# A change to a kernel

A Trainium2 kernel in Tile for eight cores. Each change is traced through the code before it is run; then its result is given, and at the end why.

## The inputs

From the reference program:

~~~python
kernel_name = 'mk_xattn_ffn_d2_seqx_r4_316195'
~~~

The reference program's inputs, by name, type and shape, before any split over the cores:

~~~text
x: bfloat16 [16, 112, 256]
ctx_1024: bfloat16 [16, 375, 256]
L0_xattn_Wq: bfloat16 [256, 256]
L0_xattn_bq: bfloat16 [256]
L0_xattn_Wk: bfloat16 [256, 256]
L0_xattn_bk: bfloat16 [256]
L0_xattn_Wv: bfloat16 [256, 256]
L0_xattn_bv: bfloat16 [256]
L0_xattn_Wo: bfloat16 [256, 256]
L0_xattn_bo: bfloat16 [256]
L0_ffn_classifier_weight: bfloat16 [40, 256]
L0_ffn_e_score_correction_bias: bfloat16 [40]
L0_ffn_gate_up_proj: bfloat16 [40, 256, 256]
L0_ffn_down_proj: bfloat16 [32, 256, 128]
L1_xattn_Wq: bfloat16 [256, 256]
L1_xattn_bq: bfloat16 [256]
L1_xattn_Wk: bfloat16 [256, 256]
L1_xattn_bk: bfloat16 [256]
L1_xattn_Wv: bfloat16 [256, 256]
L1_xattn_bv: bfloat16 [256]
L1_xattn_Wp: bfloat16 [256, 256]
L1_xattn_bp: bfloat16 [256]
L1_ffn_w_gate: bfloat16 [704, 256]
L1_ffn_w_up: bfloat16 [704, 256]
L1_ffn_w_down: bfloat16 [256, 704]
~~~

## The kernel

This version passes the check below.

~~~python
from concourse import bass, mybir
AF = mybir.ActivationFunctionType
OP = mybir.AluOpType
AX = mybir.AxisListType
BF = mybir.dt.bfloat16
F16 = mybir.dt.float16
F32 = mybir.dt.float32
F32R = mybir.dt.float32r
I32 = mybir.dt.int32
NT = 112
H = 256
NC = 384
NE = 32
FF = 704
MAGIC = 4194304.0
TIE = 1.0 + 2.0 ** -21
SHIFT = (2.0, 16.0)
def input_shard_spec():
    s = ("core_a", "core_b", "hbm")
    return {"x": (s, None, None), "ctx_1024": (s, None, None)}
def kernel(tc, ins, outs):
    nc = tc.nc
    V, S, G, T = nc.vector, nc.scalar, nc.gpsimd, nc.tensor
    out = outs[0]
    with (
        tc.sbuf_pool(name="cst", bufs=1) as cst,
        tc.sbuf_pool(name="wk", bufs=2) as wk,
        tc.sbuf_pool(name="wk3", bufs=2) as wk3,
        tc.tile_pool(name="ps_s", bufs=6, space=bass.MemoryType.PSUM) as ps_s,
        tc.tile_pool(name="ps_o", bufs=2, space=bass.MemoryType.PSUM) as ps_o,
    ):
        def ps(pool, dt=F32):
            n = 512 if dt in (F32, F32R) else 1024
            return pool.tile([128, n], dt, tag="t", name="ps")
        x_in = []
        for b in range(2):
            t = cst.tile([NT, H], BF, name=f"xin{b}")
            nc.scalar.dma_start(out=t[:], in_=ins["x"][b])
            x_in.append(t)
        ctxT = cst.tile([128, 2, 2, NC], BF, name="ctxT")
        def ld_ctx(b):
            c = ins["ctx_1024"][b]
            nc.sync.dma_start_transpose(out=ctxT[:, :, b, 0:368], in_=c[0:368, :])
            nc.sync.dma_start_transpose(out=ctxT[:, :, b, 368:384], in_=c[359:375, :])
        wqT, wkT, woT = {}, {}, {}
        wvT = cst.tile([128, 2, 512], BF, name="wvT")
        def ld_w(dst, name):
            nc.sync.dma_start_transpose(out=dst, in_=ins[name][:, :])
        for L in range(2):
            wqT[L] = cst.tile([128, 2, H], BF, name=f"wqT{L}")
            wkT[L] = cst.tile([128, 2, H], BF, name=f"wkT{L}")
            woT[L] = cst.tile([128, 2, H], BF, name=f"woT{L}")
        p0, p1 = "L0_xattn_", "L1_xattn_"
        wnat = {}
        for n in (p0 + "Wk", p0 + "Wq", p0 + "Wv", p1 + "Wv", p0 + "Wo"):
            t = cst.tile([128, 2, H], BF, name="n_" + n)
            nc.scalar.dma_start(out=t[:], in_=ins[n].rearrange("(a p) h -> p a h", p=128))
            wnat[n] = t
        ld_ctx(0)
        ld_ctx(1)
        wcn = cst.tile([40, H], BF, name="wcn")
        nc.scalar.dma_start(out=wcn[:], in_=ins["L0_ffn_classifier_weight"][:, :])
        wcT = cst.tile([128, 2, 40], BF, name="wcT")
        gu = ins["L0_ffn_gate_up_proj"].rearrange("e i h -> (e i) h")
        dn = ins["L0_ffn_down_proj"].rearrange("e h i -> (e h) i")
        wgu, wdn = [], []
        for g in range(8):
            t = cst.tile([128, 2, 1024], BF, name=f"wgu{g}")
            nc.sync.dma_start_transpose(out=t[:], in_=gu[g * 1024:(g + 1) * 1024, :])
            wgu.append(t)
            t = cst.tile([128, 1, 1024], BF, name=f"wdn{g}")
            nc.sync.dma_start_transpose(out=t[:], in_=dn[g * 1024:(g + 1) * 1024, :])
            wdn.append(t)
            if g == 1:
                ld_w(wkT[1][:], p1 + "Wk")
                ld_w(wqT[1][:], p1 + "Wq")
                ld_w(woT[1][:], p1 + "Wp")
        brow = cst.tile([128, 7, H], BF, name="brow")
        G.memset(brow[:], 0.0)
        for i, n in enumerate((p0 + "bq", p0 + "bv", p1 + "bv", p0 + "bo", p1 + "bq", p1 + "bp")):
            G.dma_start(out=brow[0:1, i, :], in_=ins[n].rearrange("(o h) -> o h", o=1))
        BQ, BV, BO = (0, 4), 1, (3, 5)
        ebias = cst.tile([NT, 40], BF, name="ebias")
        G.dma_start(
            out=ebias[:],
            in_=ins["L0_ffn_e_score_correction_bias"].rearrange("(o h) -> o h", o=1).broadcast_to([NT, 40]),
        )
        fw_g = cst.tile([128, 6, H], BF, name="fw_g")
        fw_u = cst.tile([128, 6, H], BF, name="fw_u")
        fw_d = cst.tile([128, 2, 768], BF, name="fw_d")
        G.memset(fw_d[:, :, FF:768], 0.0)
        for t, n in ((fw_g, "L1_ffn_w_gate"), (fw_u, "L1_ffn_w_up")):
            G.memset(t[:, 5, :], 0.0)
            w = ins[n]
            G.dma_start(out=t[:, 0:5, :], in_=w[0:640, :].rearrange("(a p) h -> p a h", p=128))
            G.dma_start(out=t[0:64, 5, :], in_=w[640:704, :])
        G.dma_start(out=fw_d[:, :, 0:FF], in_=ins["L1_ffn_w_down"].rearrange("(a p) h -> p a h", p=128))
        onesf = cst.tile([128, 128], F32, name="onesf")
        G.memset(onesf[:], 1.0)
        identf = cst.tile([128, 128], F32, name="identf")
        G.affine_select(out=identf[:], in_=onesf[:], compare_op=OP.is_equal, fill=0.0, base=0,
                        pattern=[[-1, 128]], channel_multiplier=1)
        ident = cst.tile([128, 128], F16, name="ident")
        V.tensor_copy(out=ident[:], in_=identf[:])
        identb = cst.tile([128, 128], BF, name="identb")
        V.tensor_copy(out=identb[:], in_=identf[:])
        ones = cst.tile([128, 128], BF, name="ones")
        V.memset(ones[:], 1.0)
        mhalf = cst.tile([128, 1], F32, name="mhalf")
        V.memset(mhalf[:], -0.5)
        ma = cst.tile([128, 1], F32, name="ma")
        mb = cst.tile([128, 1], F32, name="mb")
        cmask = cst.tile([128, 1], F32, name="cmask")
        G.affine_select(out=ma[:], in_=onesf[:, 0:1], compare_op=OP.is_ge, fill=0.0, base=111,
                        pattern=[[0, 1]], channel_multiplier=-1)
        G.affine_select(out=mb[:], in_=onesf[:, 0:1], compare_op=OP.is_ge, fill=0.0, base=-121,
                        pattern=[[0, 1]], channel_multiplier=1)
        V.tensor_tensor(out=cmask[:], in0=ma[:], in1=mb[:], op=OP.add)
        pidx = cst.tile([128, 1], I32, name="pidx")
        G.iota(pidx[:], pattern=[[0, 1]], base=0, channel_multiplier=1)
        pand = cst.tile([128, 1], I32, name="pand")
        V.tensor_single_scalar(out=pand[:], in_=pidx[:], scalar=16, op=OP.bitwise_and)
        pf = cst.tile([128, 1], F32, name="pf")
        V.tensor_copy(out=pf[:], in_=pand[:])
        qmask = cst.tile([128, 2, 2], F32, name="qmask")
        for L, sc in ((0, 0.25), (1, -0.25)):
            V.tensor_scalar(out=qmask[:, L, 1:2], in0=pf[:], scalar1=sc / 16.0, scalar2=None, op0=OP.mult)
            V.tensor_scalar(out=qmask[:, L, 0:1], in0=pf[:], scalar1=-sc / 16.0, scalar2=sc, op0=OP.mult, op1=OP.add)
        selc = cst.tile([128, 32], F32, name="selc")
        G.tensor_tensor(out=selc[:], in0=identf[:, 0:32], in1=identf[:, 32:64], op=OP.add)
        sel = cst.tile([128, 32], F16, name="sel")
        G.tensor_copy(out=sel[:], in_=selc[:])
        kT = {}
        vt = {}
        e_t = {}
        for L in range(2):
            for b in range(2):
                kT[L, b] = cst.tile([128, 2, NC], F32R if L == 0 else F16, name=f"kT{L}{b}")
                v = cst.tile([128, 3, 16, 17], F16, name=f"v{L}{b}")
                V.memset(v[:, 0:2, :, 16:17], 1.0)
                V.tensor_copy(out=v[:, 2, :, 16], in_=cmask[:].broadcast_to([128, 16]))
                vt[L, b] = v
        for b in range(2):
            t = cst.tile([128, 2, 12 * 224 + 16], BF, name=f"e{b}")
            G.memset(t[:, :, 12 * 224:], 0.0)
            e_t[b] = t
        whl = [cst.tile([NT, 128], F16, name=f"whl{b}") for b in range(2)]
        for b in range(2):
            V.memset(whl[b][:, 64:128], 0.0)
        def layernorm(x, b, hl):
            st = wk.tile([NT, 6], F32, name="st")
            mv = wk.tile([NT, 2], F32, name="mv")
            rs = wk.tile([NT, 2], F32, name="rs")
            V.bn_stats(out=st[:], in_=x[:])
            V.bn_aggr(out=mv[:], in_=st[:])
            V.tensor_scalar(out=rs[:, 0:1], in0=mv[:, 1:2], scalar1=1e-5, scalar2=None, op0=OP.add)
            G.tensor_tensor(out=rs[:, 1:2], in0=rs[:, 0:1], in1=mhalf[:NT, :], op=OP.pow)
            xn = wk.tile([NT, H], F32, name="xn")
            xh = wk.tile([NT, 2, H], F16, name="xh")
            def norm(o):
                V.tensor_scalar(out=o, in0=x[:], scalar1=mv[:, 0:1], scalar2=rs[:, 1:2],
                                op0=OP.subtract, op1=OP.mult)
            if hl:
                norm(xh[:, 0, :])
            norm(xn[:])
            if hl:
                V.tensor_tensor(out=xh[:, 1, :], in0=xn[:], in1=xh[:, 0, :], op=OP.subtract)
            return xn, xh
        def transposed(src, dt=F16, nb=4, dst=None, cols=NT):
            p = ps(ps_s, dt)
            for i in range(nb):
                T.transpose(p[:, i * NT:(i + 1) * NT], src[:, i * 128:(i + 1) * 128],
                            (ident if dt == F16 else identb)[:NT, :NT])
            V.tensor_copy(out=dst[:, 0:nb * NT], in_=p[:, 0:nb * NT])
        def pe_w(name, dst, eng):
            p = ps(ps_s, BF)
            pv = p[:, 0:512].rearrange("p (k r) -> p k r", k=2)
            for k in range(2):
                for a in range(2):
                    T.transpose(pv[:, k, a * 128:(a + 1) * 128], wnat[name][:, a, k * 128:(k + 1) * 128], identb[:])
            eng(out=dst, in_=pv)
        def pe_wc():
            p = ps(ps_s, BF)
            for k in range(2):
                T.transpose(p[:, k * 40:(k + 1) * 40], wcn[:, k * 128:(k + 1) * 128], identb[:40, :40])
            V.tensor_copy(out=wcT[:].rearrange("p k e -> p (k e)"), in_=p[:, 0:80])
        def kv_proj(L, b):
            for m in range(2):
                p = ps(ps_s)
                for k in range(2):
                    T.matmul(p[:, :NC], wkT[L][:, k, m * 128:(m + 1) * 128], ctxT[:, k, b, :],
                             start=k == 0, stop=k == 1)
                S.copy(out=kT[L, b][:, m, :], in_=p[:, :NC])
                yield
        def v_proj(b):
            for blk in range(3):
                p = ps(ps_s)
                for k in range(2):
                    T.matmul(p[:], ctxT[:, k, b, blk * 128:(blk + 1) * 128], wvT[:, k, :],
                             start=k == 0, stop=False)
                T.matmul(p[:], ones[:], brow[:, BV:BV + 2, :].rearrange("p a h -> p (a h)"), start=False, stop=True)
                for L in range(2):
                    src = p[:, L * 256:(L + 1) * 256].rearrange("p (h d) -> p h d", d=16)
                    if blk == 2:
                        S.activation(out=vt[L, b][:, blk, :, 0:16], in_=src, func=AF.Copy, scale=cmask[:])
                    else:
                        V.tensor_copy(out=vt[L, b][:, blk, :, 0:16], in_=src)
                yield
        def attention(L, b, x, x_new):
            xn, xh = layernorm(x, b, True)
            xT = wk.tile([128, 4 * NT], F16, name="xT")
            transposed(xh[:].rearrange("p a h -> p (a h)"), dst=xT)
            qp = wk.tile([128, 2, 2, NT], F32R if L == 0 else F16, name=f"qp{L}")
            pq = ps(ps_s)
            for m in range(2):
                o = pq[:, m * NT:(m + 1) * NT]
                for i in range(4):
                    T.matmul(o, wqT[L][:, i % 2, m * 128:(m + 1) * 128], xT[:, i * NT:(i + 1) * NT],
                             start=i == 0, stop=False)
                T.matmul(o, brow[:, BQ[L], m * 128:(m + 1) * 128], ones[:, :NT], start=False, stop=True)
            for m in range(2):
                V.tensor_tensor(out=qp[:, m], in0=pq[:, m * NT:(m + 1) * NT].unsqueeze(1).broadcast_to([128, 2, NT]),
                                in1=qmask[:, L, :].unsqueeze(2).broadcast_to([128, 2, NT]), op=OP.mult)
            yield
            e = e_t[b][:].bitcast(F16) if L == 0 else e_t[b][:]
            ev = [e[:, m, 0:12 * 224].rearrange("p (j k c) -> p j k c", j=4, k=3) for m in range(2)]
            po = ps(ps_o)
            for m in range(2):
                for ks in ((0, 1), (2,)):
                    sp = [ps(ps_s) for _ in range(4)]
                    for i, k in enumerate(ks):
                        for j in range(4):
                            T.matmul(sp[j][:, i * 224:(i + 1) * 224],
                                     kT[L, b][32 * j:32 * j + 32, m, k * 128:(k + 1) * 128],
                                     qp[32 * j:32 * j + 32, m].rearrange("p a c -> p (a c)"),
                                     start=True, stop=True, tile_position=(32 * j, 0))
                    for j in range(4):
                        n = len(ks)
                        S.activation(out=ev[m][:, j, ks[0]:ks[0] + n, :],
                                     in_=sp[j][:, 0:n * 224].rearrange("p (k c) -> p k c", c=224),
                                     func=AF.Exp, bias=-SHIFT[L])
                    yield
                for h in range(8):
                    j, par = h // 2, h % 2
                    hd = m * 8 + h
                    for k in range(3):
                        off = (j * 3 + k) * 224 + par * NT
                        T.matmul(po[:, hd * 17:(hd + 1) * 17], e[:, m, off:off + 128], vt[L, b][:, k, hd, :],
                                 start=k == 0, stop=k == 2)
                yield
            pov = po[:NT, 0:272].rearrange("p (h d) -> p h d", d=17)
            rz = wk.tile([NT, 16], F32, name="rz")
            V.reciprocal(out=rz[:], in_=pov[:, :, 16])
            on = wk.tile([NT, H], F32, name="on")
            oh = wk.tile([NT, 2, H], F16, name="oh")
            V.tensor_tensor(out=on[:].rearrange("p (h d) -> p h d", d=16), in0=pov[:, :, 0:16],
                            in1=rz[:].unsqueeze(2).broadcast_to([NT, 16, 16]), op=OP.mult)
            S.copy(out=oh[:, 0, :], in_=on[:])
            V.tensor_tensor(out=oh[:, 1, :], in0=on[:], in1=oh[:, 0, :], op=OP.subtract)
            oT = wk.tile([128, 4 * NT], F16, name="oT")
            transposed(oh[:].rearrange("p a h -> p (a h)"), dst=oT)
            pw = ps(ps_s)
            for i in range(4):
                T.matmul(pw[:NT, :H], oT[:, i * NT:(i + 1) * NT], woT[L][:, i % 2, :], start=i == 0, stop=False)
            T.matmul(pw[:NT, :H], ones[:, :NT], brow[:, BO[L], :], start=False, stop=True)
            V.tensor_tensor(out=x_new[:], in0=pw[:NT, :H], in1=x[:], op=OP.add)
            yield
        def moe(b, x, x_new):
            xn, xh = layernorm(x, b, True)
            xT = wk.tile([128, 4 * NT], F16, name="mxT")
            transposed(xh[:].rearrange("p a h -> p (a h)"), dst=xT)
            pl = ps(ps_s)
            for i in range(4):
                T.matmul(pl[:NT, :40], xT[:, i * NT:(i + 1) * NT], wcT[:, i % 2, :], start=i == 0, stop=i == 3)
            lg = wk.tile([NT, 40], F32, name="lg")
            V.tensor_copy(out=lg[:], in_=pl[:NT, 0:40])
            sm = wk.tile([NT, 8], F32, name="sm")
            V.tensor_reduce(out=sm[:, 0:1], in_=lg[:], axis=AX.X, op=OP.max, negate=True)
            ex = wk.tile([NT, 40], F32, name="ex")
            S.activation(out=ex[:], in_=lg[:], func=AF.Exp, bias=sm[:, 0:1], accum_out=sm[:, 1:2])
            V.reciprocal(out=sm[:, 2:3], in_=sm[:, 1:2])
            bs = wk.tile([NT, 40], F32, name="bs")
            V.scalar_tensor_tensor(out=bs[:], in0=ex[:], scalar=sm[:, 2:3], in1=ebias[:], op0=OP.mult, op1=OP.add)
            m8 = wk.tile([NT, 8], F32, name="m8")
            V.max(out=m8[:], in_=bs[:])
            V.memset(m8[:, 6:8], -3e38)
            mr = wk.tile([NT, 40], F32, name="mr")
            V.match_replace(out=mr[:], in_to_replace=m8[:], in_values=bs[:], imm_value=-1e30)
            V.tensor_tensor(out=mr[:], in0=mr[:], in1=bs[:], op=OP.is_lt)
            V.tensor_scalar(out=ex[:], in0=ex[:], scalar1=sm[:, 2:3], scalar2=2.5, op0=OP.mult, op1=OP.mult)
            w = wk.tile([NT, 40], F32, name="w")
            V.tensor_tensor(out=w[:], in0=ex[:], in1=mr[:], op=OP.mult)
            V.tensor_copy(out=whl[b][:, 0:32], in_=w[:, 0:32])
            V.tensor_tensor(out=whl[b][:, 32:64], in0=w[:, 0:32], in1=whl[b][:, 0:32], op=OP.subtract)
            V.tensor_reduce(out=sm[:, 3:4], in_=w[:, 32:40], axis=AX.X, op=OP.add)
            pt = ps(ps_s, F16)
            T.transpose(pt[:, :NT], whl[b][:], ident[:NT, :NT])
            wT = wk.tile([128, NT], F16, name="wT")
            V.tensor_copy(out=wT[:], in_=pt[:, :NT])
            base = wk.tile([NT, H], F32, name="base")
            V.scalar_tensor_tensor(out=base[:], in0=xn[:], scalar=sm[:, 3:4], in1=x[:], op0=OP.mult, op1=OP.add)
            yield
            acc = ps(ps_o)
            pend = None
            def down(g, hh, hl):
                for e in range(4):
                    for i, t in enumerate((hh, hl)):
                        T.matmul(acc[:NT, :H], t[:, e * NT:(e + 1) * NT], wdn[g][:, 0, e * 256:(e + 1) * 256],
                                 start=g == 0 and e == 0 and i == 0, stop=g == 7 and e == 3 and i == 1)
            for g in range(8):
                pg, pu, pw = ps(ps_s), ps(ps_s), ps(ps_s)
                for u, p in ((0, pg), (1, pu)):
                    for e in range(4):
                        c = e * 256 + u * 128
                        for i in range(4):
                            T.matmul(p[:, e * NT:(e + 1) * NT], wgu[g][:, i % 2, c:c + 128],
                                     xT[:, i * NT:(i + 1) * NT], start=i == 0, stop=i == 3)
                for e in range(4):
                    T.matmul(pw[:, e * NT:(e + 1) * NT], sel[:, g * 4 + e:g * 4 + e + 1].broadcast_to([128, 128]), wT[:], start=True, stop=True)
                n = 4 * NT
                wb = wk3.tile([128, n], F32, name="wb")
                S.copy(out=wb[:], in_=pw[:, :n])
                sg = wk3.tile([128, n], F32, name="sg")
                S.activation(out=sg[:], in_=pg[:, :n], func=AF.Tanh, scale=0.5)
                t1 = wk3.tile([128, n], F32, name="t1")
                V.scalar_tensor_tensor(out=t1[:], in0=sg[:], scalar=1.0, in1=pu[:, :n], op0=OP.add, op1=OP.mult)
                G.tensor_tensor(out=wb[:], in0=t1[:], in1=wb[:], op=OP.mult)
                h = wk3.tile([128, n], F32, name="h")
                V.scalar_tensor_tensor(out=h[:], in0=wb[:], scalar=0.5, in1=pg[:, :n], op0=OP.mult, op1=OP.mult)
                hh = wk3.tile([128, n], F16, name="hh")
                S.copy(out=hh[:], in_=h[:])
                hl = wk3.tile([128, n], F16, name="hl")
                V.tensor_tensor(out=hl[:], in0=h[:], in1=hh[:], op=OP.subtract)
                if pend:
                    down(*pend)
                pend = (g, hh, hl)
                yield
            down(*pend)
            V.tensor_tensor(out=x_new[:], in0=acc[:NT, :H], in1=base[:], op=OP.add)
            yield
        def fq(src, dst, P, nb, pool, M):
            n = nb * 16
            def b3(t):
                return t.rearrange("p (a c) -> p a c", c=16)
            am = pool.tile([P, nb], F32, name="fq_am")
            V.tensor_reduce(out=am[:], in_=b3(src), axis=AX.X, op=OP.max, apply_absolute_value=True)
            sc = pool.tile([P, nb], F32, name="fq_sc")
            V.tensor_scalar(out=sc[:], in0=am[:], scalar1=TIE / 6.0, scalar2=1e-12, op0=OP.mult, op1=OP.max)
            iv = pool.tile([P, nb], F32, name="fq_iv")
            V.reciprocal(out=iv[:], in_=sc[:])
            y = pool.tile([P, n], F32, name="fq_y")
            M.tensor_tensor(out=b3(y[:]), in0=b3(src), in1=iv[:].unsqueeze(2).broadcast_to([P, nb, 16]), op=OP.mult)
            u = pool.tile([P, n], F32, name="fq_u")
            S.activation(out=u[:], in_=y[:], func=AF.Abs, scale=MAGIC)
            V.scalar_tensor_tensor(out=y[:], in0=u[:], scalar=1.25 * MAGIC, in1=y[:], op0=OP.max, op1=OP.add)
            V.scalar_tensor_tensor(out=y[:], in0=u[:], scalar=1.25 * MAGIC, in1=y[:], op0=OP.max, op1=OP.subtract)
            V.tensor_scalar(out=sc[:], in0=am[:], scalar1=-1.0 / 6.0, scalar2=-1e-12, op0=OP.mult, op1=OP.min)
            M.tensor_tensor(out=b3(dst), in0=b3(y[:]), in1=sc[:].unsqueeze(2).broadcast_to([P, nb, 16]), op=OP.mult)
        fgT = cst.tile([128, 2, 768], F16, name="fgT")
        fuT = cst.tile([128, 2, 768], F16, name="fuT")
        fdT = cst.tile([128, 6, H], BF, name="fdT")
        def ffn_weights():
            for t, dT in ((fw_g, fgT), (fw_u, fuT)):
                q = t[:].bitcast(F16)
                for a in range(0, 6, 2):
                    fq(t[:, a:a + 2, :].rearrange("p a h -> p (a h)"), q[:, a:a + 2, :].rearrange("p a h -> p (a h)"),
                       128, 32, wk, G)
                    for i in (a, a + 1):
                        nc.sync.dma_start_transpose(out=dT[:, :, i * 128:(i + 1) * 128], in_=q[:, i, :])
                    yield
            q = fw_d
            for a in range(2):
                for c in range(2):
                    fq(fw_d[:, a, c * 352:(c + 1) * 352], q[:, a, c * 352:(c + 1) * 352], 128, 22, wk, G)
                nc.sync.dma_start_transpose(out=fdT[:, :, a * 128:(a + 1) * 128], in_=q[:, a, :])
                yield
        mine = cst.tile([NT, 2, H], BF, name="mine")
        def ffn(b, x):
            xn, _ = layernorm(x, b, False)
            xq = wk.tile([NT, H], F16, name="xq")
            fq(xn[:], xq[:], NT, 16, wk, V)
            xT = wk.tile([128, 2 * NT], F16, name="fxT")
            transposed(xq[:], nb=2, dst=xT)
            yield
            pp = []
            for wT_ in (fgT, fuT):
                for c in range(2):
                    p = ps(ps_s)
                    for k in range(2):
                        T.matmul(p[:NT, :352], xT[:, k * NT:(k + 1) * NT], wT_[:, k, c * 352:(c + 1) * 352],
                                 start=k == 0, stop=k == 1)
                    pp.append(p)
            hq = wk.tile([NT, 768], BF, name="hq")
            V.memset(hq[:, FF:768], 0.0)
            for c in range(2):
                sg = wk.tile([NT, 352], F32, name="fsg")
                S.activation(out=sg[:], in_=pp[c][:NT, :352], func=AF.Tanh, scale=0.5)
                h = wk.tile([NT, 352], F32, name="fh")
                V.scalar_tensor_tensor(out=sg[:], in0=sg[:], scalar=1.0, in1=pp[2 + c][:NT, :352],
                                       op0=OP.add, op1=OP.mult)
                V.scalar_tensor_tensor(out=h[:], in0=sg[:], scalar=0.5, in1=pp[c][:NT, :352],
                                       op0=OP.mult, op1=OP.mult)
                fq(h[:], hq[:, c * 352:(c + 1) * 352], NT, 22, wk, V)
            yield
            hT = wk.tile([128, 6 * NT], BF, name="hT")
            transposed(hq[:], dt=BF, nb=6, dst=hT)
            pd = ps(ps_s)
            for k in range(6):
                T.matmul(pd[:NT, :H], hT[:, k * NT:(k + 1) * NT], fdT[:, k, :], start=k == 0, stop=k == 5)
            V.tensor_tensor(out=mine[:, b, :], in0=pd[:NT, :H], in1=x[:], op=OP.add)
            yield
        def run(*gens):
            gens = list(gens)
            while gens:
                for g in list(gens):
                    try:
                        next(g)
                    except StopIteration:
                        gens.remove(g)
        xs = {(i, b): cst.tile([NT, H], F32, name=f"x{i}{b}") for i in range(1, 4) for b in range(2)}
        pe_w(p0 + "Wk", wkT[0][:], V.tensor_copy)
        pe_w(p0 + "Wq", wqT[0][:], S.copy)
        run(kv_proj(0, 0))
        pe_w(p0 + "Wv", wvT[:, :, 0:256], V.tensor_copy)
        pe_w(p1 + "Wv", wvT[:, :, 256:512], S.copy)
        run(v_proj(0))
        pe_w(p0 + "Wo", woT[0][:], V.tensor_copy)
        run(attention(0, 0, x_in[0], xs[1, 0]))
        run(kv_proj(0, 1))
        run(v_proj(1))
        pe_wc()
        run(attention(0, 1, x_in[1], xs[1, 1]), moe(0, xs[1, 0], xs[2, 0]))
        run(kv_proj(1, 0), kv_proj(1, 1))
        run(attention(1, 0, xs[2, 0], xs[3, 0]), moe(1, xs[1, 1], xs[2, 1]))
        run(ffn_weights())
        run(attention(1, 1, xs[2, 1], xs[3, 1]), ffn(0, xs[3, 0]))
        run(ffn(1, xs[3, 1]))
        every = cst.tile([NT, 8, 2 * H], BF, name="every")
        with tc.collective(replica_groups=[list(range(8))], shared_outs=[every[:]], sems=1) as cc:
            (recv,) = cc.sems
            cc.remote_dma_broadcast_einops(every[:], mine[:].rearrange("p a h -> p (a h)"), remote_sem=recv,
                                           repeat="R p f -> S p R f")
            cc.wait_inc(recv, 16, acquire=[every[:]])
        ov = out.rearrange("(r b) t h -> t r b h", b=2)
        ev = every[:].rearrange("p r (b h) -> p r b h", b=2)
        nc.sync.dma_start(out=ov, in_=ev)
~~~

## The check

Each version is built for the chip and then run in the instruction-level simulator with its race detector on. The run must end, and the outputs must be finite and agree with the reference within bounds. A version can fail by a data race, a semaphore race, a deadlock, NaN or inf, wrong values, a read of memory that it has not written, or a refusal by the build. The simulator fills memory that was never written with NaN and refuses most reads of bytes that still belong to an earlier tile. Tile gives a tile its slot at its first write; tiles of one tag take their slots in the order in which the code first writes them, while other ready work may be reordered; a deadlock over slots is found when the kernel is built.

## Change 1, to the kernel above

~~~diff
--- before.py
+++ after.py
@@ -26,12 +26,48 @@
         tc.sbuf_pool(name="cst", bufs=1) as cst,
         tc.sbuf_pool(name="wk", bufs=2) as wk,
         tc.sbuf_pool(name="wk3", bufs=2) as wk3,
-        tc.tile_pool(name="ps_s", bufs=6, space=bass.MemoryType.PSUM) as ps_s,
-        tc.tile_pool(name="ps_o", bufs=2, space=bass.MemoryType.PSUM) as ps_o,
+        tc.tile_pool(name="ps_s", bufs=2, space=bass.MemoryType.PSUM) as ps_s,
+        tc.tile_pool(name="ps_o", bufs=1, space=bass.MemoryType.PSUM) as ps_o,
+        tc.tile_pool(name="ps_g", bufs=3, space=bass.MemoryType.PSUM) as ps_g,
+        tc.tile_pool(name="ps_w", bufs=1, space=bass.MemoryType.PSUM) as ps_w,
+        tc.tile_pool(name="ps_a", bufs=1, space=bass.MemoryType.PSUM) as ps_a,
     ):
         def ps(pool, dt=F32):
             n = 512 if dt in (F32, F32R) else 1024
             return pool.tile([128, n], dt, tag="t", name="ps")
+        onesf = cst.tile([128, 128], F32, name="onesf")
+        G.memset(onesf[:], 1.0)
+        identf = cst.tile([128, 128], F32, name="identf")
+        G.affine_select(out=identf[:], in_=onesf[:], compare_op=OP.is_equal, fill=0.0, base=0,
+                        pattern=[[-1, 128]], channel_multiplier=1)
+        ident = cst.tile([128, 128], F16, name="ident")
+        V.tensor_copy(out=ident[:], in_=identf[:])
+        identb = cst.tile([128, 128], BF, name="identb")
+        V.tensor_copy(out=identb[:], in_=identf[:])
+        mhalf = cst.tile([128, 1], F32, name="mhalf")
+        V.memset(mhalf[:], -0.5)
+        ma = cst.tile([128, 1], F32, name="ma")
+        mb = cst.tile([128, 1], F32, name="mb")
+        cmask = cst.tile([128, 1], F32, name="cmask")
+        G.affine_select(out=ma[:], in_=onesf[:, 0:1], compare_op=OP.is_ge, fill=0.0, base=111,
+                        pattern=[[0, 1]], channel_multiplier=-1)
+        G.affine_select(out=mb[:], in_=onesf[:, 0:1], compare_op=OP.is_ge, fill=0.0, base=-121,
+                        pattern=[[0, 1]], channel_multiplier=1)
+        V.tensor_tensor(out=cmask[:], in0=ma[:], in1=mb[:], op=OP.add)
+        pidx = cst.tile([128, 1], I32, name="pidx")
+        G.iota(pidx[:], pattern=[[0, 1]], base=0, channel_multiplier=1)
+        pand = cst.tile([128, 1], I32, name="pand")
+        V.tensor_single_scalar(out=pand[:], in_=pidx[:], scalar=16, op=OP.bitwise_and)
+        pf = cst.tile([128, 1], F32, name="pf")
+        V.tensor_copy(out=pf[:], in_=pand[:])
+        qmask = cst.tile([128, 2, 2], F32, name="qmask")
+        for L, sc in ((0, 0.25), (1, -0.25)):
+            V.tensor_scalar(out=qmask[:, L, 1:2], in0=pf[:], scalar1=sc / 16.0, scalar2=None, op0=OP.mult)
+            V.tensor_scalar(out=qmask[:, L, 0:1], in0=pf[:], scalar1=-sc / 16.0, scalar2=sc, op0=OP.mult, op1=OP.add)
+        selc = cst.tile([128, 32], F32, name="selc")
+        G.tensor_tensor(out=selc[:], in0=identf[:, 0:32], in1=identf[:, 32:64], op=OP.add)
+        sel = cst.tile([128, 32], F16, name="sel")
+        G.tensor_copy(out=sel[:], in_=selc[:])
         x_in = []
         for b in range(2):
             t = cst.tile([NT, H], BF, name=f"xin{b}")
@@ -61,6 +97,40 @@
         wcn = cst.tile([40, H], BF, name="wcn")
         nc.scalar.dma_start(out=wcn[:], in_=ins["L0_ffn_classifier_weight"][:, :])
         wcT = cst.tile([128, 2, 40], BF, name="wcT")
+        bcol = cst.tile([128, 4, 2], BF, name="bcol")
+        bqc = cst.tile([128, 4, 2], F32, name="bqc")
+        bob = cst.tile([NT, 2, H], BF, name="bob")
+        bof = [cst.tile([NT, H], F32, name=f"bof{L}") for L in range(2)]
+        ebias = cst.tile([NT, 40], BF, name="ebias")
+        def ld_bias():
+            for i, n in enumerate((p0 + "bq", p0 + "bv", p1 + "bq", p1 + "bv")):
+                nc.scalar.dma_start(out=bcol[:, i, :], in_=ins[n].rearrange("(m p) -> p m", p=128))
+            for i, n in enumerate((p0 + "bo", p1 + "bp")):
+                nc.scalar.dma_start(out=bob[:, i, :],
+                                    in_=ins[n].rearrange("(o h) -> o h", o=1).broadcast_to([NT, H]))
+            nc.scalar.dma_start(
+                out=ebias[:],
+                in_=ins["L0_ffn_e_score_correction_bias"].rearrange("(o h) -> o h", o=1).broadcast_to([NT, 40]),
+            )
+            G.tensor_copy(out=bqc[:], in_=bcol[:])
+        def out_bias(L, pool):
+            p = ps(pool)
+            for m in range(2):
+                T.matmul(p[:NT, :H], bcol[:, 2 * L + 1, m:m + 1].broadcast_to([128, NT]), woT[L][:, m, :],
+                         start=m == 0, stop=m == 1)
+            V.tensor_tensor(out=bof[L][:], in0=p[:NT, :H], in1=bob[:, L, :], op=OP.add)
+        fw_g = cst.tile([128, 6, H], BF, name="fw_g")
+        fw_u = cst.tile([128, 6, H], BF, name="fw_u")
+        fw_d = cst.tile([128, 2, 768], BF, name="fw_d")
+        def ld_ffn():
+            G.memset(fw_d[:, :, FF:768], 0.0)
+            for t, n in ((fw_g, "L1_ffn_w_gate"), (fw_u, "L1_ffn_w_up")):
+                G.memset(t[:, 5, :], 0.0)
+                w = ins[n]
+                nc.sync.dma_start(out=t[:, 0:5, :], in_=w[0:640, :].rearrange("(a p) h -> p a h", p=128))
+                nc.sync.dma_start(out=t[0:64, 5, :], in_=w[640:704, :])
+            nc.sync.dma_start(out=fw_d[:, :, 0:FF], in_=ins["L1_ffn_w_down"].rearrange("(a p) h -> p a h", p=128))
+        ld_bias()
         gu = ins["L0_ffn_gate_up_proj"].rearrange("e i h -> (e i) h")
         dn = ins["L0_ffn_down_proj"].rearrange("e h i -> (e h) i")
         wgu, wdn = [], []
@@ -75,71 +145,18 @@
                 ld_w(wkT[1][:], p1 + "Wk")
                 ld_w(wqT[1][:], p1 + "Wq")
                 ld_w(woT[1][:], p1 + "Wp")
-        brow = cst.tile([128, 7, H], BF, name="brow")
-        G.memset(brow[:], 0.0)
-        for i, n in enumerate((p0 + "bq", p0 + "bv", p1 + "bv", p0 + "bo", p1 + "bq", p1 + "bp")):
-            G.dma_start(out=brow[0:1, i, :], in_=ins[n].rearrange("(o h) -> o h", o=1))
-        BQ, BV, BO = (0, 4), 1, (3, 5)
-        ebias = cst.tile([NT, 40], BF, name="ebias")
-        G.dma_start(
-            out=ebias[:],
-            in_=ins["L0_ffn_e_score_correction_bias"].rearrange("(o h) -> o h", o=1).broadcast_to([NT, 40]),
-        )
-        fw_g = cst.tile([128, 6, H], BF, name="fw_g")
-        fw_u = cst.tile([128, 6, H], BF, name="fw_u")
-        fw_d = cst.tile([128, 2, 768], BF, name="fw_d")
-        G.memset(fw_d[:, :, FF:768], 0.0)
-        for t, n in ((fw_g, "L1_ffn_w_gate"), (fw_u, "L1_ffn_w_up")):
-            G.memset(t[:, 5, :], 0.0)
-            w = ins[n]
-            G.dma_start(out=t[:, 0:5, :], in_=w[0:640, :].rearrange("(a p) h -> p a h", p=128))
-            G.dma_start(out=t[0:64, 5, :], in_=w[640:704, :])
-        G.dma_start(out=fw_d[:, :, 0:FF], in_=ins["L1_ffn_w_down"].rearrange("(a p) h -> p a h", p=128))
-        onesf = cst.tile([128, 128], F32, name="onesf")
-        G.memset(onesf[:], 1.0)
-        identf = cst.tile([128, 128], F32, name="identf")
-        G.affine_select(out=identf[:], in_=onesf[:], compare_op=OP.is_equal, fill=0.0, base=0,
-                        pattern=[[-1, 128]], channel_multiplier=1)
-        ident = cst.tile([128, 128], F16, name="ident")
-        V.tensor_copy(out=ident[:], in_=identf[:])
-        identb = cst.tile([128, 128], BF, name="identb")
-        V.tensor_copy(out=identb[:], in_=identf[:])
-        ones = cst.tile([128, 128], BF, name="ones")
-        V.memset(ones[:], 1.0)
-        mhalf = cst.tile([128, 1], F32, name="mhalf")
-        V.memset(mhalf[:], -0.5)
-        ma = cst.tile([128, 1], F32, name="ma")
-        mb = cst.tile([128, 1], F32, name="mb")
-        cmask = cst.tile([128, 1], F32, name="cmask")
-        G.affine_select(out=ma[:], in_=onesf[:, 0:1], compare_op=OP.is_ge, fill=0.0, base=111,
-                        pattern=[[0, 1]], channel_multiplier=-1)
-        G.affine_select(out=mb[:], in_=onesf[:, 0:1], compare_op=OP.is_ge, fill=0.0, base=-121,
-                        pattern=[[0, 1]], channel_multiplier=1)
-        V.tensor_tensor(out=cmask[:], in0=ma[:], in1=mb[:], op=OP.add)
-        pidx = cst.tile([128, 1], I32, name="pidx")
-        G.iota(pidx[:], pattern=[[0, 1]], base=0, channel_multiplier=1)
-        pand = cst.tile([128, 1], I32, name="pand")
-        V.tensor_single_scalar(out=pand[:], in_=pidx[:], scalar=16, op=OP.bitwise_and)
-        pf = cst.tile([128, 1], F32, name="pf")
-        V.tensor_copy(out=pf[:], in_=pand[:])
-        qmask = cst.tile([128, 2, 2], F32, name="qmask")
-        for L, sc in ((0, 0.25), (1, -0.25)):
-            V.tensor_scalar(out=qmask[:, L, 1:2], in0=pf[:], scalar1=sc / 16.0, scalar2=None, op0=OP.mult)
-            V.tensor_scalar(out=qmask[:, L, 0:1], in0=pf[:], scalar1=-sc / 16.0, scalar2=sc, op0=OP.mult, op1=OP.add)
-        selc = cst.tile([128, 32], F32, name="selc")
-        G.tensor_tensor(out=selc[:], in0=identf[:, 0:32], in1=identf[:, 32:64], op=OP.add)
-        sel = cst.tile([128, 32], F16, name="sel")
-        G.tensor_copy(out=sel[:], in_=selc[:])
+        ld_ffn()
         kT = {}
         vt = {}
         e_t = {}
         for L in range(2):
             for b in range(2):
                 kT[L, b] = cst.tile([128, 2, NC], F32R if L == 0 else F16, name=f"kT{L}{b}")
-                v = cst.tile([128, 3, 16, 17], F16, name=f"v{L}{b}")
-                V.memset(v[:, 0:2, :, 16:17], 1.0)
-                V.tensor_copy(out=v[:, 2, :, 16], in_=cmask[:].broadcast_to([128, 16]))
-                vt[L, b] = v
+        for b in range(2):
+            v = cst.tile([128, 3, 32, 17], F16, name=f"v{b}")
+            G.memset(v[:, 0:2, :, 16:17], 1.0)
+            G.tensor_copy(out=v[:, 2, :, 16], in_=cmask[:].broadcast_to([128, 32]))
+            vt[b] = v
         for b in range(2):
             t = cst.tile([128, 2, 12 * 224 + 16], BF, name=f"e{b}")
             G.memset(t[:, :, 12 * 224:], 0.0)
@@ -173,7 +190,7 @@
                             (ident if dt == F16 else identb)[:NT, :NT])
             V.tensor_copy(out=dst[:, 0:nb * NT], in_=p[:, 0:nb * NT])
         def pe_w(name, dst, eng):
-            p = ps(ps_s, BF)
+            p = ps(ps_g, BF)
             pv = p[:, 0:512].rearrange("p (k r) -> p k r", k=2)
             for k in range(2):
                 for a in range(2):
@@ -186,7 +203,7 @@
             V.tensor_copy(out=wcT[:].rearrange("p k e -> p (k e)"), in_=p[:, 0:80])
         def kv_proj(L, b):
             for m in range(2):
-                p = ps(ps_s)
+                p = ps(ps_g)
                 for k in range(2):
                     T.matmul(p[:, :NC], wkT[L][:, k, m * 128:(m + 1) * 128], ctxT[:, k, b, :],
                              start=k == 0, stop=k == 1)
@@ -194,20 +211,20 @@
                 yield
         def v_proj(b):
             for blk in range(3):
-                p = ps(ps_s)
+                p = ps(ps_g)
                 for k in range(2):
                     T.matmul(p[:], ctxT[:, k, b, blk * 128:(blk + 1) * 128], wvT[:, k, :],
-                             start=k == 0, stop=False)
-                T.matmul(p[:], ones[:], brow[:, BV:BV + 2, :].rearrange("p a h -> p (a h)"), start=False, stop=True)
-                for L in range(2):
-                    src = p[:, L * 256:(L + 1) * 256].rearrange("p (h d) -> p h d", d=16)
-                    if blk == 2:
-                        S.activation(out=vt[L, b][:, blk, :, 0:16], in_=src, func=AF.Copy, scale=cmask[:])
-                    else:
-                        V.tensor_copy(out=vt[L, b][:, blk, :, 0:16], in_=src)
+                             start=k == 0, stop=k == 1)
+                src = p[:].rearrange("p (h d) -> p h d", d=16)
+                if blk == 2:
+                    S.activation(out=vt[b][:, blk, :, 0:16], in_=src, func=AF.Copy, scale=cmask[:])
+                else:
+                    V.tensor_copy(out=vt[b][:, blk, :, 0:16], in_=src)
                 yield
         def attention(L, b, x, x_new):
             xn, xh = layernorm(x, b, True)
+            xb = wk.tile([NT, H], F32, name="xb")
+            G.tensor_tensor(out=xb[:], in0=x[:], in1=bof[L][:], op=OP.add)
             xT = wk.tile([128, 4 * NT], F16, name="xT")
             transposed(xh[:].rearrange("p a h -> p (a h)"), dst=xT)
             qp = wk.tile([128, 2, 2, NT], F32R if L == 0 else F16, name=f"qp{L}")
@@ -216,37 +233,43 @@
                 o = pq[:, m * NT:(m + 1) * NT]
                 for i in range(4):
                     T.matmul(o, wqT[L][:, i % 2, m * 128:(m + 1) * 128], xT[:, i * NT:(i + 1) * NT],
-                             start=i == 0, stop=False)
-                T.matmul(o, brow[:, BQ[L], m * 128:(m + 1) * 128], ones[:, :NT], start=False, stop=True)
+                             start=i == 0, stop=i == 3)
             for m in range(2):
-                V.tensor_tensor(out=qp[:, m], in0=pq[:, m * NT:(m + 1) * NT].unsqueeze(1).broadcast_to([128, 2, NT]),
-                                in1=qmask[:, L, :].unsqueeze(2).broadcast_to([128, 2, NT]), op=OP.mult)
+                V.scalar_tensor_tensor(
+                    out=qp[:, m], in0=pq[:, m * NT:(m + 1) * NT].unsqueeze(1).broadcast_to([128, 2, NT]),
+                    scalar=bqc[:, 2 * L, m:m + 1], in1=qmask[:, L, :].unsqueeze(2).broadcast_to([128, 2, NT]),
+                    op0=OP.add, op1=OP.mult)
             yield
             e = e_t[b][:].bitcast(F16) if L == 0 else e_t[b][:]
             ev = [e[:, m, 0:12 * 224].rearrange("p (j k c) -> p j k c", j=4, k=3) for m in range(2)]
             po = ps(ps_o)
-            for m in range(2):
-                for ks in ((0, 1), (2,)):
-                    sp = [ps(ps_s) for _ in range(4)]
-                    for i, k in enumerate(ks):
-                        for j in range(4):
+            for jp in (1, 0):
+                js = (2 * jp, 2 * jp + 1)
+                for combo in (((0, 0), (0, 1)), ((1, 0), (1, 1)), ((0, 2), (1, 2))):
+                    sp = {j: ps(ps_s) for j in js}
+                    for i, (m, k) in enumerate(combo):
+                        for j in js:
                             T.matmul(sp[j][:, i * 224:(i + 1) * 224],
                                      kT[L, b][32 * j:32 * j + 32, m, k * 128:(k + 1) * 128],
                                      qp[32 * j:32 * j + 32, m].rearrange("p a c -> p (a c)"),
                                      start=True, stop=True, tile_position=(32 * j, 0))
-                    for j in range(4):
-                        n = len(ks)
-                        S.activation(out=ev[m][:, j, ks[0]:ks[0] + n, :],
-                                     in_=sp[j][:, 0:n * 224].rearrange("p (k c) -> p k c", c=224),
+                    for j in js:
+                        m0, k0 = combo[0]
+                        if m0 == combo[1][0]:
+                            dst = ev[m0][:, j, 0:2, :]
+                        else:
+                            c0 = (j * 3 + 2) * 224
+                            dst = e[:, :, c0:c0 + 224]
+                        S.activation(out=dst, in_=sp[j][:, 0:448].rearrange("p (k c) -> p k c", c=224),
                                      func=AF.Exp, bias=-SHIFT[L])
-                    yield
-                for h in range(8):
-                    j, par = h // 2, h % 2
-                    hd = m * 8 + h
-                    for k in range(3):
-                        off = (j * 3 + k) * 224 + par * NT
-                        T.matmul(po[:, hd * 17:(hd + 1) * 17], e[:, m, off:off + 128], vt[L, b][:, k, hd, :],
-                                 start=k == 0, stop=k == 2)
+                for m in range(2):
+                    for h in range(4 * jp, 4 * jp + 4):
+                        j, par = h // 2, h % 2
+                        hd = m * 8 + h
+                        for k in range(3):
+                            off = (j * 3 + k) * 224 + par * NT
+                            T.matmul(po[:, hd * 17:(hd + 1) * 17], e[:, m, off:off + 128],
+                                     vt[b][:, k, L * 16 + hd, :], start=k == 0, stop=k == 2)
                 yield
             pov = po[:NT, 0:272].rearrange("p (h d) -> p h d", d=17)
             rz = wk.tile([NT, 16], F32, name="rz")
@@ -261,9 +284,8 @@
             transposed(oh[:].rearrange("p a h -> p (a h)"), dst=oT)
             pw = ps(ps_s)
             for i in range(4):
-                T.matmul(pw[:NT, :H], oT[:, i * NT:(i + 1) * NT], woT[L][:, i % 2, :], start=i == 0, stop=False)
-            T.matmul(pw[:NT, :H], ones[:, :NT], brow[:, BO[L], :], start=False, stop=True)
-            V.tensor_tensor(out=x_new[:], in0=pw[:NT, :H], in1=x[:], op=OP.add)
+                T.matmul(pw[:NT, :H], oT[:, i * NT:(i + 1) * NT], woT[L][:, i % 2, :], start=i == 0, stop=i == 3)
+            V.tensor_tensor(out=x_new[:], in0=pw[:NT, :H], in1=xb[:], op=OP.add)
             yield
         def moe(b, x, x_new):
             xn, xh = layernorm(x, b, True)
@@ -287,12 +309,13 @@
             mr = wk.tile([NT, 40], F32, name="mr")
             V.match_replace(out=mr[:], in_to_replace=m8[:], in_values=bs[:], imm_value=-1e30)
             V.tensor_tensor(out=mr[:], in0=mr[:], in1=bs[:], op=OP.is_lt)
-            V.tensor_scalar(out=ex[:], in0=ex[:], scalar1=sm[:, 2:3], scalar2=2.5, op0=OP.mult, op1=OP.mult)
+            V.tensor_scalar(out=ex[:], in0=ex[:], scalar1=sm[:, 2:3], scalar2=1.25, op0=OP.mult, op1=OP.mult)
             w = wk.tile([NT, 40], F32, name="w")
             V.tensor_tensor(out=w[:], in0=ex[:], in1=mr[:], op=OP.mult)
             V.tensor_copy(out=whl[b][:, 0:32], in_=w[:, 0:32])
             V.tensor_tensor(out=whl[b][:, 32:64], in0=w[:, 0:32], in1=whl[b][:, 0:32], op=OP.subtract)
             V.tensor_reduce(out=sm[:, 3:4], in_=w[:, 32:40], axis=AX.X, op=OP.add)
+            V.tensor_scalar(out=sm[:, 3:4], in0=sm[:, 3:4], scalar1=2.0, scalar2=None, op0=OP.mult)
             pt = ps(ps_s, F16)
             T.transpose(pt[:, :NT], whl[b][:], ident[:NT, :NT])
             wT = wk.tile([128, NT], F16, name="wT")
@@ -300,7 +323,7 @@
             base = wk.tile([NT, H], F32, name="base")
             V.scalar_tensor_tensor(out=base[:], in0=xn[:], scalar=sm[:, 3:4], in1=x[:], op0=OP.mult, op1=OP.add)
             yield
-            acc = ps(ps_o)
+            acc = ps(ps_a)
             pend = None
             def down(g, hh, hl):
                 for e in range(4):
@@ -308,7 +331,7 @@
                         T.matmul(acc[:NT, :H], t[:, e * NT:(e + 1) * NT], wdn[g][:, 0, e * 256:(e + 1) * 256],
                                  start=g == 0 and e == 0 and i == 0, stop=g == 7 and e == 3 and i == 1)
             for g in range(8):
-                pg, pu, pw = ps(ps_s), ps(ps_s), ps(ps_s)
+                pg, pu, pw = ps(ps_g), ps(ps_g), ps(ps_w)
                 for u, p in ((0, pg), (1, pu)):
                     for e in range(4):
                         c = e * 256 + u * 128
@@ -318,19 +341,17 @@
                 for e in range(4):
                     T.matmul(pw[:, e * NT:(e + 1) * NT], sel[:, g * 4 + e:g * 4 + e + 1].broadcast_to([128, 128]), wT[:], start=True, stop=True)
                 n = 4 * NT
-                wb = wk3.tile([128, n], F32, name="wb")
-                S.copy(out=wb[:], in_=pw[:, :n])
                 sg = wk3.tile([128, n], F32, name="sg")
                 S.activation(out=sg[:], in_=pg[:, :n], func=AF.Tanh, scale=0.5)
-                t1 = wk3.tile([128, n], F32, name="t1")
-                V.scalar_tensor_tensor(out=t1[:], in0=sg[:], scalar=1.0, in1=pu[:, :n], op0=OP.add, op1=OP.mult)
-                G.tensor_tensor(out=wb[:], in0=t1[:], in1=wb[:], op=OP.mult)
+                t0 = wk3.tile([128, n], F32, name="t0")
+                V.scalar_tensor_tensor(out=t0[:], in0=sg[:], scalar=1.0, in1=pg[:, :n], op0=OP.add, op1=OP.mult)
+                V.tensor_tensor(out=t0[:], in0=t0[:], in1=pu[:, :n], op=OP.mult)
                 h = wk3.tile([128, n], F32, name="h")
-                V.scalar_tensor_tensor(out=h[:], in0=wb[:], scalar=0.5, in1=pg[:, :n], op0=OP.mult, op1=OP.mult)
+                V.tensor_tensor(out=h[:], in0=t0[:], in1=pw[:, :n], op=OP.mult)
                 hh = wk3.tile([128, n], F16, name="hh")
                 S.copy(out=hh[:], in_=h[:])
                 hl = wk3.tile([128, n], F16, name="hl")
-                V.tensor_tensor(out=hl[:], in0=h[:], in1=hh[:], op=OP.subtract)
+                G.tensor_tensor(out=hl[:], in0=h[:], in1=hh[:], op=OP.subtract)
                 if pend:
                     down(*pend)
                 pend = (g, hh, hl)
@@ -375,30 +396,29 @@
                 nc.sync.dma_start_transpose(out=fdT[:, :, a * 128:(a + 1) * 128], in_=q[:, a, :])
                 yield
         mine = cst.tile([NT, 2, H], BF, name="mine")
-        def ffn(b, x):
+        def ffn(b, x, pools):
             xn, _ = layernorm(x, b, False)
             xq = wk.tile([NT, H], F16, name="xq")
             fq(xn[:], xq[:], NT, 16, wk, V)
             xT = wk.tile([128, 2 * NT], F16, name="fxT")
             transposed(xq[:], nb=2, dst=xT)
             yield
-            pp = []
-            for wT_ in (fgT, fuT):
-                for c in range(2):
-                    p = ps(ps_s)
+            hq = wk.tile([NT, 768], BF, name="hq")
+            V.memset(hq[:, FF:768], 0.0)
+            for c in range(2):
+                pp = []
+                for wT_ in (fgT, fuT):
+                    p = ps(pools[c])
                     for k in range(2):
                         T.matmul(p[:NT, :352], xT[:, k * NT:(k + 1) * NT], wT_[:, k, c * 352:(c + 1) * 352],
                                  start=k == 0, stop=k == 1)
                     pp.append(p)
-            hq = wk.tile([NT, 768], BF, name="hq")
-            V.memset(hq[:, FF:768], 0.0)
-            for c in range(2):
                 sg = wk.tile([NT, 352], F32, name="fsg")
-                S.activation(out=sg[:], in_=pp[c][:NT, :352], func=AF.Tanh, scale=0.5)
+                S.activation(out=sg[:], in_=pp[0][:NT, :352], func=AF.Tanh, scale=0.5)
                 h = wk.tile([NT, 352], F32, name="fh")
-                V.scalar_tensor_tensor(out=sg[:], in0=sg[:], scalar=1.0, in1=pp[2 + c][:NT, :352],
+                V.scalar_tensor_tensor(out=sg[:], in0=sg[:], scalar=1.0, in1=pp[0][:NT, :352],
                                        op0=OP.add, op1=OP.mult)
-                V.scalar_tensor_tensor(out=h[:], in0=sg[:], scalar=0.5, in1=pp[c][:NT, :352],
+                V.scalar_tensor_tensor(out=h[:], in0=sg[:], scalar=0.5, in1=pp[1][:NT, :352],
                                        op0=OP.mult, op1=OP.mult)
                 fq(h[:], hq[:, c * 352:(c + 1) * 352], NT, 22, wk, V)
             yield
@@ -419,22 +439,27 @@
                         gens.remove(g)
         xs = {(i, b): cst.tile([NT, H], F32, name=f"x{i}{b}") for i in range(1, 4) for b in range(2)}
         pe_w(p0 + "Wk", wkT[0][:], V.tensor_copy)
-        pe_w(p0 + "Wq", wqT[0][:], S.copy)
         run(kv_proj(0, 0))
+        pe_w(p0 + "Wq", wqT[0][:], V.tensor_copy)
         pe_w(p0 + "Wv", wvT[:, :, 0:256], V.tensor_copy)
         pe_w(p1 + "Wv", wvT[:, :, 256:512], S.copy)
         run(v_proj(0))
         pe_w(p0 + "Wo", woT[0][:], V.tensor_copy)
+        out_bias(0, ps_w)
         run(attention(0, 0, x_in[0], xs[1, 0]))
         run(kv_proj(0, 1))
         run(v_proj(1))
         pe_wc()
-        run(attention(0, 1, x_in[1], xs[1, 1]), moe(0, xs[1, 0], xs[2, 0]))
+        run(attention(0, 1, x_in[1], xs[1, 1]))
         run(kv_proj(1, 0), kv_proj(1, 1))
-        run(attention(1, 0, xs[2, 0], xs[3, 0]), moe(1, xs[1, 1], xs[2, 1]))
+        out_bias(1, ps_w)
+        run(moe(0, xs[1, 0], xs[2, 0]))
+        run(attention(1, 0, xs[2, 0], xs[3, 0]))
+        run(moe(1, xs[1, 1], xs[2, 1]))
         run(ffn_weights())
-        run(attention(1, 1, xs[2, 1], xs[3, 1]), ffn(0, xs[3, 0]))
-        run(ffn(1, xs[3, 1]))
+        run(ffn(0, xs[3, 0], (ps_s, ps_s)))
+        run(attention(1, 1, xs[2, 1], xs[3, 1]))
+        run(ffn(1, xs[3, 1], (ps_s, ps_g)))
         every = cst.tile([NT, 8, 2 * H], BF, name="every")
         with tc.collective(replica_groups=[list(range(8))], shared_outs=[every[:]], sems=1) as cc:
             (recv,) = cc.sems
~~~

### Trace

**Step 1. The hunks in order.**
- Pools: `ps_s` 6→2, `ps_o` 2→1, new `ps_g` 3, `ps_w` 1, `ps_a` 1. Constants `onesf`…`sel` move to the front; `ones` disappears.
- Biases: `brow` goes. `bcol`, `bqc`, `bob`, `bof` arrive, with `ld_bias` on the scalar queue and `out_bias`. `ld_ffn` moves its loads to sync.
- `vt` is now per `b`, [128,3,32,17], initialised by `G`.
- `pe_w`, `kv_proj`, `v_proj` use `ps_g`; the V bias matmul is gone.
- Attention: `xb`, `scalar_tensor_tensor` for `qp`, j-pairs in the order 1, 0 with three combos, no bias matmuls.
- MoE: factor 1.25, `sm[:, 3:4]` doubled, `acc` in `ps_a`, `wb`/`t1` replaced by `t0`, `hl` on `G`.
- FFN: two PSUM tiles per `c`, pools by argument. The tail runs nearly serially.

**Step 2. PSUM space.** 2+1+3+1+1 = 8 tiles of one 2 KiB bank each: F32 512×4, or 2-byte 1024×2. Exactly eight banks are used, so the allocation fits.

**Step 3. SBUF.** Removed: `brow` 3584 B, `ones` 256 B, `wb` and `t1` 2×2×1792 = 7168 B. Added: `bob` 1024, `bof` 2048, `xb` 2×1024, `t0` 3584, and tens of bytes for `bcol`/`bqc`. V storage is unchanged: 4×3×16×17 against 2×3×32×17 elements. The total shrinks.

**Step 4. Removed names.** Does anything still read `brow`, `ones`, `BQ`, `BV` or `BO`? Their readers were `v_proj` and the two bias matmuls of attention, all rewritten. `vt[L, b]` has become `vt[b]` at its writers and at its reader. No old name is left.

**Step 5. Bias loads.** `bcol[:, i, :]` takes `"(m p) -> p m"`, [128,2] from a 256-vector; the source's last dim steps 128 elements. The Trainium skill's DMA page describes a strided last dim as one descriptor per element, slow but working; 256 elements over 16 engines is far from 65,535. There is no cast, so the ACT queue is legal. The four DMAs fill i = 0..3 before `G.tensor_copy(out=bqc[:], in_=bcol[:])`, and Tile orders that read after them. `bob[:, i, :]` receives [NT,H] for i = 0, 1. All bytes have a writer.

**Step 6. Bias indices.** The order is bq0, bv0, bq1, bv1. `bqc[:, 2 * L, m:m + 1]` gives bq0 at L=0 and bq1 at L=1. `bcol[:, 2 * L + 1, ...]` gives bv0 and bv1. Partition p of column m holds channel 128m+p, matching output channel p of `pq` block m. The operation (q+bq)·qmask matches the old result. Only in0 is PSUM; the scalar is an F32 [128,1] and in1 is SBUF. The operands are legal.

**Step 7. Moving bv past the softmax.** The old value rows were (v+bv)·cmask, with cmask in the denominator column. Normalised weights over unmasked keys sum to one, so the result is attention(v)+bv, and after Wo it contributes Wo·bv. `out_bias` computes the sum over m and p of `bcol`·`woT[L][:, m, :]` for every token row, K=128, M=112, then adds `bob`. `woT[0]` is written by `pe_w` just before; `woT[1]` by `ld_w` at g==1. Then `xb = x + bof[L]` replaces x in the final add. The algebra holds for L=1 too, since `rz` normalises its weights whatever the sign of the score.

**Step 8. V layout.** `p[:]` splits into 32 heads; columns 0:256 come from layer-0 Wv and 256:512 from layer 1. Reader index `L * 16 + hd` gives 0..15, then 16..31. Column 16 is 1.0 for blocks 0 and 1 and cmask for block 2, over all 32 heads. Every element of the 17-wide moving operand is written.

**Step 9. Score combos, first pair jp=1, j=2,3.** Combo 1: (0,0),(0,1) → `ev[0][:, j, 0:2, :]`. Combo 2: the same for m=1. Combo 3: (0,2),(1,2) → `e[:, :, c0:c0+224]`, c0=(3j+2)·224, dims m and c, matching the source's slots 0 and 1. All six blocks per j are written. The two row tiles of a combo write different tiles `sp[j]`, hence different live banks, which the PSUM page requires of row tiles. `sp` slot reuse waits for the exp.

**Step 10. The 128-wide read of `e`.** Par 1 reads from block start+112 for 128 columns, 16 into the next block. For j=3, k=2 that is columns 2688..2703, zeroed by `G.memset(t[:, :, 12 * 224:], 0.0)`. For j=2, k=2 it is block 9, j=3, written in the same pair. For j=1, k=2 it is block 6, j=2: would it be unwritten? The loop is `for jp in (1, 0)`, so block 6 was written during jp=1. In ascending order this would have failed; here it closes. For j=0, k=2 the next block is j=1's, also written.

**Step 11. `po` bank.** Sixteen groups of 17 columns, each running k=0,1,2 without interruption. A start clears only the bank's bits; finished groups keep their data. The split order of hd (4..7, 12..15, 0..3, 8..11) changes nothing. No group is open when another starts.

**Step 12. Slots.** Attention never holds more than two `ps_s` tiles: the transpose, `pq`, `sp`×2, the transpose, `pw`. Each is released by a reader that needs no later `ps_s` tile. MoE g=0 takes two of three `ps_g` slots; g=1's `pg` takes the third, and its `pu` waits for g=0's `pg`, freed by the `t0` instruction. `ps_w` waits for `h` of g−1, which needs only tiles already written. `down(g-1)` is emitted after `hl` of g; with two buffers, hh/hl g−1 and g coexist and g+1 waits for `down(g-1)`, already emitted. At g=7 the last `down` follows. `acc` in `ps_a` is freed by the final add before the next moe. FFN holds two per `c`; the c=1 pair waits for the c=0 elementwise reads. No cycle appears.

**Step 13. MoE arithmetic.** Old: (tanh+1)·pu·w(2.5)·0.5·pg. New: (tanh+1)·pg·pu·w(1.25). They are equal. The identity-expert weight halves too, and the added `scalar1=2.0` restores it before `base` reads it. `t0` and `h` each take one PSUM input. `hl` on `G` reads `h` and `hh`, both SBUF. The GpSimd operands `xb`, `bqc` and `v` are SBUF as well.

**Step 14. FFN and tail.** `pp[0]` is gate and `pp[1]` up, for the same c; `hq` columns 0:704 plus the memset are complete. The product order changes only rounding, a faint risk at quantisation ties. `ffn(0)` follows `ffn_weights` and attention (1,0); `ffn(1)` follows attention (1,1). `xs[1,0]` precedes moe(0). `wkT[1]` arrives before use by dependency. The transposes all stay on sync.

**Step 15. Forecast.** No fault was found. The riskiest new access is the 16-column overrun of `e` at j=1, k=2, closed by `for jp in (1, 0)`. Small residual doubts are the strided 2-byte bias load and the slot schedule. A pass is expected.

Verdict before the run: it passes the check (chance of passing: 85 in 100).

### Result

The version passed the check.

## Why change 1 passed

A near version read memory that it had not written, or went out of bounds:

~~~text
concourse.bass_interp.WorkerFailure: Worker process crashed during simulation: 1 (exit code 1), 2 (exit code 1), 3 (exit code 1), 4 (exit code 1), 5 (exit code 1), 6 (exit code 1), 7 (exit code 1), 8 (exit code 1)
Worker 1 raised RuntimeError: Attempt to read data for sbuf tensor e0_248 (id: 68) accessed memory that's partially uninitialized
(The other workers' errors are in this exception's `raised`, and on stderr.)
~~~

From that version to this one:

~~~diff
--- before.py
+++ after.py
@@ -244,5 +244,5 @@
             ev = [e[:, m, 0:12 * 224].rearrange("p (j k c) -> p j k c", j=4, k=3) for m in range(2)]
             po = ps(ps_o)
-            for jp in range(2):
+            for jp in (1, 0):
                 js = (2 * jp, 2 * jp + 1)
                 for combo in (((0, 0), (0, 1)), ((1, 0), (1, 1)), ((0, 2), (1, 2))):
~~~

The place most easily broken is the 128-wide stationary read `e[:, m, off:off + 128]`. With `off = (j * 3 + k) * 224 + par * NT`, par 1 starts at column 112 of a 224-column block, so it runs 16 columns into the next block. For j=1, k=2 that is block 6, the first block of j=2.

The change splits the AV matmuls by pair of j, so they no longer follow all eight exps of a given m. What keeps the read on written bytes is `for jp in (1, 0):`. The pair j=2,3 is exponentiated first. Its own last overrun, j=3, k=2, ends in columns 2688 to 2703, zeroed by `G.memset(t[:, :, 12 * 224:], 0.0)`. When j=1 is read, block 6 is already there.

The near version differs only in `for jp in range(2):`. Its message names `e0_248`, tile `e0`, as "partially uninitialized". By the code, the only read of `e0` that can meet unwritten bytes there is j=1, k=2, par 1 in the first attention on b=0: columns 1232 to 1359, of which 1344 to 1359 were unwritten. The rule, no read of unwritten memory, comes from the message and the check; the overrun comes from the code. In the kernel before the change, the loops over `for j in range(4):` filled every block of an m before its AV matmuls.

The trace in hindsight. The forecast was right, and step 10 decided it: it found the overrun into block 6 and predicted that ascending order would fail, which the near version's run bears out.

Step 12 has one false claim: "the c=1 pair waits for the c=0 elementwise reads" holds for `ffn(0)`, which is given `(ps_s, ps_s)`, but not for `ffn(1)`, which is given `(ps_s, ps_g)`. There the c=1 pair takes its slots from `ps_g` and does not wait for the c=0 pair. The conclusion that no cycle appears is unaffected. Recounted: block 9 starts at 2016, block 12 at 2688, and PSUM takes 2+1+3+1+1 = 8 banks.

No other false step was found.

The pass settles the doubts of step 15 for the simulator: the strided bias load builds and runs, and the slot schedule finds no deadlock. It also settles the quantisation-tie risk of step 14 for these inputs. Nothing here was run on a chip.

To carry over. When a reordering moves a reader that is wider than its block ahead of some of the block writes, compute the last column it reads for each index and check that the neighbouring block is written by then.
